# A change to a kernel

A Trainium2 kernel in Tile for eight cores. Each change is traced through the code before it is run; then its result is given, and at the end why.

## The inputs

From the reference program:

~~~python
kernel_name = 'mk_cond_seq_d2_seqx_r2_f8a922'
~~~

The reference program's inputs, by name, type and shape, before any split over the cores:

~~~text
x: bfloat16 [2, 2048, 512]
cond_256: bfloat16 [2, 128]
L0_cond_norm_w: bfloat16 [512, 128]
L0_cond_up_w: bfloat16 [4096, 512]
L0_cond_down_w: bfloat16 [512, 2048]
L1_cond_Wd: bfloat16 [128, 512]
L1_cond_bd: bfloat16 [128]
L1_cond_Wu: bfloat16 [512, 128]
L1_cond_bu: bfloat16 [512]
L1_cond_Wdd: bfloat16 [65536, 128]
L1_cond_bdd: bfloat16 [65536]
L1_cond_Wdu: bfloat16 [65536, 128]
L1_cond_bdu: bfloat16 [65536]
~~~

## The kernel

This version passes the check below.

~~~python
import contextlib
import concourse.bass as bass
import concourse.tile as tile
from concourse import mybir
from concourse.masks import make_identity
from concourse.replica_groups import get_cc_xor_peer_info
_N_CORES = 8
BF = mybir.dt.bfloat16
F32 = mybir.dt.float32
ALU = mybir.AluOpType
ACT = mybir.ActivationFunctionType
AX = mybir.AxisListType
I16 = mybir.dt.int16
ALL = ("core_a", "core_b", "hbm")
def input_shard_spec():
    return {
        "x": ("core_a", ("core_b", "hbm"), None),
        "L1_cond_Wd": (ALL, None),
        "L1_cond_Wu": (ALL, None),
        "L1_cond_Wdd": (ALL, None),
        "L1_cond_bdd": (ALL,),
        "L1_cond_Wdu": (ALL, None),
        "L1_cond_bdu": (ALL,),
    }
def kernel(tc, ins, outs):
    nc = tc.nc
    out = outs[0]
    x, cond = ins["x"], ins["cond_256"]
    norm_w, up_w, down_w = ins["L0_cond_norm_w"], ins["L0_cond_up_w"], ins["L0_cond_down_w"]
    Wd, bd, Wu, bu = ins["L1_cond_Wd"], ins["L1_cond_bd"], ins["L1_cond_Wu"], ins["L1_cond_bu"]
    Wdd, bdd, Wdu, bdu = ins["L1_cond_Wdd"], ins["L1_cond_bdd"], ins["L1_cond_Wdu"], ins["L1_cond_bdu"]
    groups = [list(range(8))]
    batch = nc.vector.partition_id() // 4
    batch_a = nc.scalar.partition_id() // 4
    ET = mybir.EngineType
    with contextlib.ExitStack() as st:
        const = st.enter_context(tc.sbuf_pool(name="const", bufs=1))
        big = st.enter_context(tc.sbuf_pool(name="big", bufs=1))
        wst = st.enter_context(tc.sbuf_pool(name="wst", bufs=2))
        work = st.enter_context(tc.sbuf_pool(name="work", bufs=2))
        ps_up = st.enter_context(tc.psum_pool(name="ps_up", bufs=4))
        ps_t = st.enter_context(tc.psum_pool(name="ps_t", bufs=2))
        ps_d = st.enter_context(tc.psum_pool(name="ps_d", bufs=1))
        ps_m = st.enter_context(tc.psum_pool(name="ps_m", bufs=1))
        st.enter_context(tc.manual_schedule())
        nw = const.tile([128, 4, 128], BF, name="nw")
        nc.sync.dma_start(out=nw[:], in_=norm_w[:, :].rearrange("(k p) c -> p k c", p=128))
        cT = const.tile([128, 2], BF, name="cT")
        nc.gpsimd.dma_start(out=cT[:], in_=cond[:, :].rearrange("b h -> h b"), allow_slow_non_contiguous=True)
        xT = const.tile([128, 4, 512], BF, name="xT")
        up = [big.tile([128, 2, 4, 512], BF, name=f"up{j}", tag=f"ug{j}") for j in range(4)]
        def load_x(h):
            nc.sync.dma_start_transpose(out=xT[:, :, h * 256:h * 256 + 256], in_=x[0][h * 256:h * 256 + 256, :])
        def load_up(j, c0, c1, halves=(1, 0)):
            for half in halves:
                r0 = half * 2048 + j * 512
                nc.sync.dma_start_transpose(out=up[j][:, half, :, c0:c1], in_=up_w[r0 + c0:r0 + c1, :])
        load_x(0)
        load_up(0, 0, 256)
        load_x(1)
        load_up(0, 256, 512)
        load_up(1, 0, 512)
        load_up(2, 0, 512)
        load_up(3, 0, 512)
        dwT = [big.tile([128, 8, 512], BF, name=f"dwT{j}", tag=f"dw{j}") for j in range(2)]
        def load_dw(f0, n):
            nc.sync.dma_start_transpose(out=dwT[f0 // 8][:, f0 % 8:f0 % 8 + n, :],
                                        in_=down_w[:, f0 * 128:(f0 + n) * 128])
        load_dw(0, 8)
        load_dw(8, 4)
        load_dw(12, 4)
        wts = {}
        wts[0] = wst.tile([128, 1, 4096], BF, name="wt")
        wts[1] = wst.tile([128, 1, 4096], BF, name="wt")
        wts[2] = big.tile([128, 1, 4096], BF, name="wt2", tag="ug0")
        wts[3] = big.tile([128, 1, 4096], BF, name="wt3", tag="ug1")
        def load_w(c):
            nc.sync.dma_start_transpose(out=wts[c][:], in_=(Wdd, Wdu)[c // 2][(c % 2) * 4096:(c % 2 + 1) * 4096, :])
        load_w(0)
        load_w(1)
        x_nat = const.tile([128, 4, 512], BF, name="x_nat")
        bu_b = const.tile([128, 512], BF, name="bu_b")
        zero = const.tile([128, 512], BF, name="zero")
        nc.vector.memset(zero[:], 0.0)
        warm = ps_up.tile([128, 512], F32, name="warm", tag="up")
        for _ in range(5):
            nc.tensor.matmul(warm[:], zero[:, 0:128], zero[:], start=True, stop=True)
        gz = const.tile([128, 1], F32, name="gz")
        nc.scalar.activation(gz[:], zero[:, 0:1], ACT.Gelu)
        ones = const.tile([128, 128], F32, name="ones")
        nc.vector.memset(ones[:], 1.0)
        ones_b = const.tile([128, 1], BF, name="ones_b")
        nc.vector.memset(ones_b[:], 1.0)
        mhalf = const.tile([128, 2], F32, name="mhalf")
        nc.vector.memset(mhalf[:], -0.5)
        ident = const.tile([128, 128], BF, name="ident")
        make_identity(nc, ident[:])
        ident_f = const.tile([128, 128], F32, name="ident_f")
        pick = const.tile([128, 1], BF, name="pick")
        nc.vector.tensor_copy(pick[:], zero[:, bass.ds(batch, 1)])
        nc.vector.tensor_copy(ident_f[:], ident[:])
        ps_n = ps_t.tile([128, 4, 128], BF, name="ps_n", tag="t")
        for k in range(4):
            nc.tensor.transpose(ps_n[:, k, :], nw[:, k, :], ident[:])
        nwT = const.tile([128, 4, 128], BF, name="nwT")
        nc.vector.tensor_copy(nwT[:], ps_n[:])
        for _ in range(2):
            nc.tensor.matmul(warm[:], zero[:, 0:128], zero[:], start=True, stop=True)
        ps_s = ps_m.tile([128, 4, 2], F32, name="ps_s", tag="m")
        for k in range(4):
            nc.tensor.matmul(ps_s[:, k, :], nwT[:, k, :], cT[:], start=True, stop=True)
        for _ in range(2):
            nc.tensor.matmul(warm[:], zero[:, 0:128], zero[:], start=True, stop=True)
        sT = const.tile([128, 4], F32, name="sT")
        nc.vector.tensor_scalar_add(sT[:].unsqueeze(2), ps_s[:, :, bass.ds(batch, 1)], 1.0)
        xs0 = const.tile([128, 4, 512], BF, name="xs0")
        xs = const.tile([128, 4, 512], BF, name="xs")
        xsq = const.tile([128, 4, 512], BF, name="xsq")
        rb = {}
        mse = [const.tile([128, 2], F32, name=f"mse{h}") for h in range(2)]
        rstd = [const.tile([128, 2], F32, name=f"rstd{h}") for h in range(2)]
        dgr = [const.tile([128, 2, 128], F32, name=f"dgr{h}") for h in range(2)]
        half_c = [slice(h * 256, h * 256 + 256) for h in range(2)]
        def x_square(h):
            nc.scalar.activation(xsq[:, :, half_c[h]], xT[:, :, half_c[h]], ACT.Square)
        def x_cond(h):
            for k in range(4):
                nc.vector.tensor_scalar_mul(xs0[:, k, half_c[h]], xT[:, k, half_c[h]], sT[:, k:k + 1])
        def x_rms_mm(h):
            ps_r = ps_m.tile([128, 2], F32, name="ps_r", tag="m")
            for i in range(2):
                t = 2 * h + i
                for k in range(4):
                    nc.tensor.matmul(ps_r[:, i:i + 1], xsq[:, k, t * 128:(t + 1) * 128], ones_b[:],
                                     start=(k == 0), stop=(k == 3))
            return ps_r
        def x_rstd(h, ps_r):
            nc.vector.tensor_scalar(mse[h][:], ps_r[:], 1.0 / 512.0, 1e-6, ALU.mult, ALU.add)
            nc.gpsimd.tensor_tensor(rstd[h][:], mse[h][:], mhalf[:], ALU.pow)
            for b in range(2):
                nc.vector.tensor_scalar_mul(dgr[h][:, b, :], ident_f[:], rstd[h][:, b:b + 1])
        def x_bc(h):
            ps_b = ps_t.tile([128, 256], F32, name="ps_b", tag="t")
            nc.tensor.matmul(ps_b[:], ones[:], dgr[h][:].rearrange("p b t -> p (b t)"), start=True, stop=True)
            rb[h] = const.tile([128, 256], F32, name=f"rb{h}")
            nc.scalar.copy(rb[h][:], ps_b[:])
        def x_scaled(h):
            for k in range(4):
                nc.vector.scalar_tensor_tensor(xs[:, k, half_c[h]], xT[:, k, half_c[h]], sT[:, k:k + 1], rb[h][:],
                                               ALU.mult, ALU.mult)
        hb = [big.tile([128, 18, 256], F32, name=f"hb{h}") for h in range(2)]
        mxf = [const.tile([128, 256], F32, name=f"mxf{h}") for h in range(2)]
        SEG = ((0, 8, 0), (8, 14, 1), (14, 16, 2))
        def up_half(ps, half, j, p, h, src):
            for i in range(2):
                c = (2 * p + i) * 128
                for k in range(4):
                    nc.tensor.matmul(ps[:, i, :], up[j][:, half, k, c:c + 128], src[:, k, half_c[h]],
                                     start=(k == 0), stop=(k == 3))
        def up_ps(name):
            return ps_up.tile([128, 2, 256], F32, name=name, tag="up")
        def up_g(j, p, h, src):
            pg = up_ps("pg")
            up_half(pg, 1, j, p, h, src)
            return pg
        def up_v(j, p, h, src):
            pv = up_ps("pv")
            up_half(pv, 0, j, p, h, src)
            return pv
        def gelu(src):
            g = work.tile([128, 2, 256], F32, name="g")
            nc.scalar.activation(g[:], src[:], ACT.Gelu)
            return g
        def h_slots(j, p, h):
            f = j * 4 + 2 * p
            a = f + (f >= 8) + (f >= 14)
            return hb[h][:, a:a + 2, :]
        def absmax(h, a, b, o):
            nc.vector.tensor_reduce(o, hb[h][:, a:b, :].rearrange("p s t -> p t s"), AX.X, ALU.max,
                                    apply_absolute_value=True)
        def maxes(j, p, h):
            if (j, p) == (1, 1):
                absmax(h, 0, 8, hb[h][:, 8, :])
            elif (j, p) == (3, 0):
                absmax(h, 8, 15, hb[h][:, 15, :])
            elif (j, p) == (3, 1):
                absmax(h, 15, 18, mxf[h][:])
        def rbb(h):
            return rb[h][:].unsqueeze(1).to_broadcast([128, 2, 256])
        def gate_unscaled(pg, h):
            g0 = work.tile([128, 2, 256], F32, name="g0")
            nc.vector.tensor_tensor(g0[:], pg[:], rbb(h), ALU.mult)
            return gelu(g0)
        def val_unscaled(pv, g, j, p, h):
            v0 = work.tile([128, 2, 256], F32, name="g0")
            nc.vector.tensor_tensor(v0[:], pv[:], rbb(h), ALU.mult)
            nc.vector.tensor_tensor(h_slots(j, p, h), v0[:], g[:], ALU.mult)
        def blk(j, p, h, act=()):
            g = gelu(up_g(j, p, h, xs))
            pv = up_v(j, p, h, xs)
            for a in act:
                w_abs(*a)
            nc.vector.tensor_tensor(h_slots(j, p, h), pv[:], g[:], ALU.mult)
            maxes(j, p, h)
        x_square(0)
        x_cond(0)
        r0 = x_rms_mm(0)
        pg0 = up_g(0, 0, 0, xs0)
        x_rstd(0, r0)
        x_square(1)
        x_cond(1)
        nat = []
        for name, b_, W_ in (("nat_d", bdd, Wd[:, :].rearrange("n (k p) -> (n k) p", p=128)), ("nat_u", bdu, Wu[:, :])):
            n_ = const.tile([128, 128], BF, name=name)
            nat.append((n_, b_, W_))
        pv0 = up_v(0, 0, 0, xs0)
        x_bc(0)
        pg1 = up_g(0, 0, 1, xs0)
        r1 = x_rms_mm(1)
        g0 = gate_unscaled(pg0, 0)
        x_scaled(0)
        x_rstd(1, r1)
        for n_, b_, W_ in nat:
            nc.gpsimd.dma_start(out=n_[0:64, :], in_=b_[:].rearrange("(k p) -> k p", p=128))
            nc.gpsimd.dma_start(out=n_[64:128, :], in_=W_)
        nat = [n_ for n_, _, _ in nat]
        bd_t = const.tile([128, 1], BF, name="bd_t")
        nc.gpsimd.dma_start(out=bd_t[:], in_=bd[:].unsqueeze(1))
        bd_b = const.tile([128, 128], BF, name="bd_b")
        nc.gpsimd.dma_start(out=bd_b[:], in_=bd[:].unsqueeze(0).to_broadcast([128, 128]))
        pv1 = up_v(0, 0, 1, xs0)
        val_unscaled(pv0, g0, 0, 0, 0)
        pg = up_g(0, 1, 0, xs)
        x_bc(1)
        g1 = gate_unscaled(pg1, 1)
        g = gelu(pg)
        x_scaled(1)
        val_unscaled(pv1, g1, 0, 0, 1)
        pv = up_v(0, 1, 0, xs)
        nc.vector.tensor_tensor(h_slots(0, 1, 0), pv[:], g[:], ALU.mult)
        blk(0, 1, 1)
        sel = const.tile([128, 64, 2], BF, name="sel")
        for b in range(2):
            nc.vector.tensor_copy(sel[0:64, :, b], ident[0:64, 0:64])
            nc.vector.tensor_scalar_mul(sel[64:128, :, b], ident[64:128, 64:128], 10.0)
        def load_after(j, p, h, i):
            nc.gpsimd.tensor_copy(pace[:, i:i + 1], h_slots(j, p, h)[:, 0, 0:1])
            if i < 4:
                nc.gpsimd.dma_start(out=x_nat[:, i, :], in_=x[0][i * 128:(i + 1) * 128, :])
            else:
                nc.gpsimd.dma_start(out=bu_b[:], in_=bu[:].unsqueeze(0).to_broadcast([128, 512]))
        pace = const.tile([128, 5], F32, name="pace")
        blk(1, 0, 0)
        blk(1, 1, 0)
        blk(2, 0, 0)
        load_after(2, 0, 0, 0)
        blk(2, 1, 0)
        load_after(2, 1, 0, 1)
        bd_f = const.tile([128, 1], F32, name="bd_f")
        nc.vector.tensor_copy(bd_f[:], bd_t[:])
        wsum = const.tile([128, 8], F32, name="wsum")
        wq = [big.tile([128, 4, 512], BF, name=f"wq{j}") for j in range(4)]
        wq_j = [w[:].rearrange("p a b -> p (a b)") for w in wq]
        dw_j = [dwT[j // 2][:, (j % 2) * 4:(j % 2) * 4 + 4, :].rearrange("p a b -> p (a b)") for j in range(4)]
        wi = {}
        def w_abs(j, h):
            c = slice(h * 1024, h * 1024 + 1024)
            nc.scalar.activation(wq_j[j][:, c], dw_j[j][:, c], ACT.Abs, accum_out=wsum[:, 2 * j + h:2 * j + h + 1])
        def w_abs_dve(j, h):
            c = slice(h * 1024, h * 1024 + 1024)
            nc.vector.tensor_reduce(wsum[:, 2 * j + h:2 * j + h + 1], dw_j[j][:, c], AX.X, ALU.add,
                                    apply_absolute_value=True)
        def w_round(j):
            wi[j] = wq_j[j].bitcast(I16)
            nc.gpsimd.tensor_scalar(wi[j], dw_j[j], rsw[:], 0.0, ALU.mult, ALU.add)
        def w_clip(j):
            nc.vector.tensor_scalar(wq_j[j], wi[j], 1.0, -1.0, ALU.min, ALU.max)
        wtot = const.tile([128, 1], F32, name="wtot")
        ps_w = ps_m.tile([128, 1], F32, name="ps_w", tag="m")
        sw = const.tile([128, 1], F32, name="sw")
        rsw = const.tile([128, 1], F32, name="rsw")
        def sw_mm():
            nc.tensor.matmul(ps_w[:], ones[:], wtot[:], start=True, stop=True)
        def sw_dve():
            nc.vector.tensor_scalar(sw[:], ps_w[:], 1.0 / (512.0 * 2048.0), 1e-5, ALU.mult, ALU.max)
            nc.vector.reciprocal(rsw[:], sw[:])
        xbu = const.tile([128, 4, 512], F32, name="xbu")
        wsend = const.tile([128, 2, 2, 64], BF, name="wsend")
        every = const.tile([128, 8, 256], BF, name="every")
        pw = ps_d.tile([128, 2, 64, 2], F32, name="pw")
        def matvec(c):
            m, q = c // 2, c % 2
            if q == 0:
                nc.tensor.matmul(pw[:, m].rearrange("p a b -> p (a b)"), nat[m][:],
                                 sel[:].rearrange("p a b -> p (a b)"), start=True, stop=False, skip_group_check=True)
            for i in range(32):
                nc.tensor.matmul(pw[:, m, q * 32 + i, :], wts[c][:, 0, i * 128:(i + 1) * 128], cT[:],
                                 start=False, stop=(q == 1 and i == 31), skip_group_check=True)
        def matvec_out(m):
            for b in range(2):
                if m == 0:
                    o = wsend[:, b, 0, :].rearrange("p (k n) -> p n k", k=4)
                    i_ = pw[:, 0, :, b].rearrange("p (n k) -> p n k", k=4)
                else:
                    o = wsend[:, b, 1, :]
                    i_ = pw[:, 1, :, b]
                nc.vector.tensor_scalar_mul(o, i_, 0.1)
        mxs, dq, qbs, dgs = {}, {}, {}, {}
        def q_tr(h):
            pM = ps_t.tile([128, 2, 128], F32, name="pM", tag="t")
            for b in range(2):
                nc.tensor.transpose(pM[:, b, :], mxf[h][:, b * 128:b * 128 + 128], ident_f[:])
            return pM
        def q_scale(h, pM):
            mx = work.tile([128, 2], F32, name="mx")
            nc.vector.tensor_reduce(mx[:], pM[:], AX.X, ALU.max)
            mxs[h] = const.tile([128, 2], F32, name=f"mxs{h}")
            nc.vector.tensor_scalar(mxs[h][:], mx[:], 1e-5, 1.0 / 127.0, ALU.max, ALU.mult)
            qs = work.tile([128, 2], F32, name="qs")
            nc.vector.reciprocal(qs[:], mxs[h][:])
            dgs[h] = const.tile([128, 2, 128], F32, name=f"dg{h}")
            for b in range(2):
                nc.vector.tensor_scalar_mul(dgs[h][:, b, :], ident_f[:], qs[:, b:b + 1])
        def q_bc(h):
            qbs[h] = ps_t.tile([128, 2, 128], F32, name="qb", tag="t")
            nc.tensor.matmul(qbs[h][:], ones[:], dgs[h][:], start=True, stop=True)
        def q_dequant(h):
            dq[h] = const.tile([128, 2], F32, name=f"dq{h}")
            nc.vector.tensor_scalar_mul(dq[h][:], mxs[h][:], sw[:])
        def dqt(t):
            return dq[t // 2][:, t % 2:t % 2 + 1]
        hqs = [const.tile([128, 16, 128], BF, name=f"hq{t}") for t in range(4)]
        def q_round(t, i):
            a, b, o = SEG[i]
            c = slice(t % 2 * 128, t % 2 * 128 + 128)
            nc.vector.tensor_tensor(hqs[t][:, a:b, :].bitcast(I16), hb[t // 2][:, a + o:b + o, c],
                                    qbs[t // 2][:, t % 2, :].unsqueeze(1).to_broadcast([128, b - a, 128]), ALU.mult)
        def q_clip(t):
            nc.vector.tensor_scalar(hqs[t][:], hqs[t][:].bitcast(I16), 127.0, -128.0, ALU.min, ALU.max)
        yb = [const.tile([128, 512], BF, name=f"yb{t}") for t in range(4)]
        pys = {}
        res = big.tile([128, 4, 512], F32, name="res", tag="dw0")
        def down(t, i0, i1):
            if i0 == 0:
                pys[t] = ps_up.tile([128, 512], F32, name="py", tag="up")
            for f in range(i0, i1):
                nc.tensor.matmul(pys[t][:], hqs[t][:, f, :], wq[f // 4][:, f % 4, :], start=(f == 0), stop=(f == 15))
            if i1 == 16:
                nc.vector.scalar_tensor_tensor(yb[t][:], pys[t][:], dqt(t), x_nat[:, t, :], ALU.mult, ALU.add)
                nc.vector.scalar_tensor_tensor(res[:, t, :], pys[t][:], dqt(t), xbu[:, t, :], ALU.mult, ALU.add)
        wdT = const.tile([128, 4, 128], BF, name="wdT")
        wuT = const.tile([128, 512], BF, name="wuT")
        obs, yTs, dns = {}, {}, {}
        def ad_tr(t):
            pyT = ps_t.tile([128, 4, 128], BF, name="pyT", tag="t")
            for k in range(4):
                nc.tensor.transpose(pyT[:, k, :], yb[t][:, k * 128:(k + 1) * 128], ident[:])
            yTs[t] = work.tile([128, 4, 128], BF, name="yT")
            nc.scalar.copy(yTs[t][:], pyT[:])
        def ad_pd(t):
            pd = ps_m.tile([128, 128], F32, name="pd", tag="m")
            for k in range(4):
                nc.tensor.matmul(pd[:], wdT[:, k, :], yTs[t][:, k, :], start=(k == 0), stop=(k == 3))
            dns[t] = work.tile([128, 128], BF, name="dn")
            nc.scalar.activation(dns[t][:], pd[:], ACT.Relu, bias=bd_f[:])
        def ad_pu(t):
            pu = ps_up.tile([128, 512], F32, name="pu", tag="up")
            nc.tensor.matmul(pu[:], dns[t][:], wuT[:], start=True, stop=True)
            obs[t] = const.tile([128, 512], BF, name=f"ob{t}")
            nc.vector.tensor_tensor(obs[t][:], pu[:], res[:, t, :], ALU.add)
        T = 3
        def tr_prep():
            rdq = const.tile([128, 1], F32, name="rdq")
            nc.vector.reciprocal(rdq[:], dqt(T))
            xr = const.tile([128, 512], BF, name="xr")
            nc.vector.tensor_scalar_mul(xr[:], x_nat[:, T, :], rdq[:])
            br = const.tile([128, 128], BF, name="br")
            nc.vector.tensor_scalar_mul(br[:], bd_b[:], rdq[:])
            return xr, br
        zT = const.tile([128, 4, 128], BF, name="zT")
        obs[T] = const.tile([128, 512], BF, name="ob3")
        def tr_down(u, k, f0=0, f1=16):
            if f0 == 0 and k == 0:
                pys[T, u] = ps_up.tile([128, 4, 64], F32, name="pz", tag="up")
            p = pys[T, u][:, k, :]
            c = slice(k * 128, k * 128 + 128)
            m = slice(u * 64, u * 64 + 64)
            if f0 == 0:
                nc.tensor.matmul(p, xr[:, c], ident[:, m], start=True, stop=False)
            for f in range(f0, f1):
                nc.tensor.matmul(p, wq[f // 4][:, f % 4, c], hqs[T][:, f, m], start=False, stop=(f == 15))
        def tr_copy(u, k0, k1, eng):
            eng(zT[:, k0:k1, u * 64:u * 64 + 64], pys[T, u][:, k0:k1, :])
        dnT = const.tile([128, 128], BF, name="dnT")
        def tr_pd(u):
            m = slice(u * 64, u * 64 + 64)
            pd = ps_m.tile([128, 64], F32, name="pd", tag="m")
            nc.tensor.matmul(pd[:], br[:], ident[:, m], start=True, stop=False)
            for k in range(4):
                nc.tensor.matmul(pd[:], wdT[:, k, :], zT[:, k, m], start=False, stop=(k == 3))
            nc.scalar.activation(dnT[:, m], pd[:], ACT.Relu)
        def tr_pu(u):
            n = u * 64 + 64
            m = slice(u * 64, n)
            pu = ps_up.tile([128, 512], F32, name="pu", tag="up")
            for k in range(4):
                nc.tensor.matmul(pu[0:n, k * 128:k * 128 + 128], zT[:, k, 0:n], ident[:], start=(k == 0), stop=False,
                                 skip_group_check=True)
            nc.tensor.matmul(pu[0:n, :], dnT[:, 0:n], wuT[:], start=False, stop=True, skip_group_check=True)
            nc.vector.scalar_tensor_tensor(obs[T][m, :], pu[m, :], dqt(T)[m, :], bu_b[m, :], ALU.mult, ALU.add)
        blk(3, 0, 0)
        load_after(3, 0, 0, 2)
        blk(3, 1, 0, act=[(0, 0)])
        load_after(3, 1, 0, 3)
        blk(1, 0, 1, act=[(0, 1), (1, 0)])
        load_after(1, 0, 1, 4)
        pM = q_tr(0)
        q_scale(0, pM)
        blk(1, 1, 1, act=[(1, 1), (2, 0)])
        q_bc(0)
        q_round(0, 0)
        w_abs(2, 1)
        blk(2, 0, 1)
        w_abs(3, 0)
        q_round(0, 1)
        q_round(0, 2)
        w_abs_dve(3, 1)
        nc.vector.tensor_reduce(wtot[:], wsum[:], AX.X, ALU.add)
        pg = up_g(2, 1, 1, xs)
        g = gelu(pg)
        sw_mm()
        sw_dve()
        w_round(0)
        w_round(1)
        w_round(2)
        w_round(3)
        load_w(2)
        load_w(3)
        pv = up_v(2, 1, 1, xs)
        nc.vector.tensor_tensor(h_slots(2, 1, 1), pv[:], g[:], ALU.mult)
        q_clip(0)
        blk(3, 0, 1)
        w_clip(0)
        blk(3, 1, 1)
        w_clip(1)
        matvec(0)
        matvec(1)
        matvec_out(0)
        pM = q_tr(1)
        q_scale(1, pM)
        w_clip(2)
        q_dequant(0)
        q_dequant(1)
        down(0, 0, 4)
        q_bc(1)
        w_clip(3)
        for i in range(3):
            q_round(1, i)
        q_clip(1)
        for t in range(3):
            nc.gpsimd.tensor_tensor(xbu[:, t, :], x_nat[:, t, :], bu_b[:], ALU.add)
        down(0, 4, 16)
        matvec(2)
        matvec(3)
        matvec_out(1)
        for t in range(2, 4):
            for i in range(3):
                q_round(t, i)
            q_clip(t)
        xr, br = tr_prep()
        down(1, 0, 6)
        ad_tr(0)
        with tc.collective(replica_groups=groups, shared_outs=[every[:]], sems=1) as cc:
            (recv,) = cc.sems
            inc = cc.remote_dma_broadcast_einops(every[:], wsend[:].rearrange("p b m f -> p (b m f)"), remote_sem=recv,
                                                 repeat="R p f -> S p R f")
            cc.wait_inc(recv, inc, acquire=[every[:]])
        nc.vector.tensor_copy(wdT[:].rearrange("p k (r n) -> p k r n", r=8),
                              every[:, :, bass.ds(batch * 128, 64)].rearrange("p r (k n) -> p k r n", k=4))
        nc.scalar.copy(wuT[:].rearrange("p (r d) -> p r d", r=8), every[:, :, bass.ds(batch_a * 128 + 64, 64)])
        down(1, 6, 16)
        ad_pd(0)
        down(2, 0, 3)
        ad_tr(1)
        ad_pu(0)
        down(2, 3, 6)
        ad_pd(1)
        down(2, 6, 9)
        ad_pu(1)
        down(2, 9, 16)
        tr_down(0, 0)
        ad_tr(2)
        tr_down(0, 1)
        ad_pd(2)
        tr_down(0, 2)
        ad_pu(2)
        tr_down(0, 3)
        tr_copy(0, 0, 4, nc.scalar.copy)
        tr_down(1, 0)
        tr_pd(0)
        tr_down(1, 1)
        tr_pu(0)
        tr_copy(1, 0, 2, nc.scalar.copy)
        tr_down(1, 2)
        tr_copy(1, 2, 3, nc.scalar.copy)
        tr_down(1, 3)
        tr_copy(1, 3, 4, nc.vector.tensor_copy)
        tr_pd(1)
        tr_pu(1)
        gat = [big.tile([128, 7, 512], BF, name=f"gat{t}", tag=f"ug{t}") for t in range(4)]
        rows = out[:, :, :].rearrange("b (r s p) d -> s p (b r) d", r=4, p=128)
        parts = [(t, slice(0, 128)) for t in range(3)] + [(T, slice(0, 64)), (T, slice(64, 128))]
        sem, pieces = {}, []
        for n, (t, m) in enumerate(parts):
            for rs in ((range(1, 4), range(4, 6), range(6, 8)) if n < 4 else
                       (range(1, 3), range(4, 6), range(3, 7, 3), range(7, 8))):
                for r in rs:
                    sem[n, r] = len(pieces)
                pieces.append((n, rs))
        with tc.collective(replica_groups=groups, shared_outs=[g[:] for g in gat], sems=len(pieces)) as cc:
            for arm in tc.SwitchCoreId([ET.Pool, ET.SP], n=128):
                rank = arm.logical % 8
                if rank:
                    peer = get_cc_xor_peer_info(arm.logical, rank)
                    for n, (t, m) in enumerate(parts):
                        cc.remote_dma(gat[t][m, rank - 1, :], obs[t][m, :], remote_sem=cc.sems[sem[n, rank]],
                                      pid=peer.peer_pid, routing_id=peer.peer_routing_id,
                                      dma_engine_mask=peer.peer_dma_mask)
                else:
                    cc.wait_entry_barrier(synchronizes=[g[:] for g in gat])
                    for i, (n, rs) in enumerate(pieces):
                        t, m = parts[n]
                        if rs[0] == 1:
                            nc.sync.dma_start(out=rows[t][m, 0, :], in_=obs[t][m, :])
                        part = gat[t][m, rs[0] - 1:rs[-1]:rs.step, :]
                        inc = sum(get_cc_xor_peer_info(arm.logical | r, r).peer_dma_mask.bit_count() for r in rs)
                        cc.wait_inc(cc.sems[i], inc, acquire=[part])
                        nc.sync.dma_start(out=rows[t][m, rs[0]:rs[-1] + 1:rs.step, :], in_=part)
~~~

## The check

Each version is built for the chip and then run in the instruction-level simulator with its race detector on. The run must end, and the outputs must be finite and agree with the reference within bounds. A version can fail by a data race, a semaphore race, a deadlock, NaN or inf, wrong values, a read of memory that it has not written, or a refusal by the build. The simulator fills memory that was never written with NaN and refuses most reads of bytes that still belong to an earlier tile. Tile gives a tile its slot at its first write; tiles of one tag take their slots in the order in which the code first writes them, while other ready work may be reordered; a deadlock over slots is found when the kernel is built.

## Change 1, to the kernel above

~~~diff
--- before.py
+++ after.py
@@ -56,8 +56,9 @@
                 r0 = half * 2048 + j * 512
                 nc.sync.dma_start_transpose(out=up[j][:, half, :, c0:c1], in_=up_w[r0 + c0:r0 + c1, :])
         load_x(0)
-        load_up(0, 0, 256)
+        load_up(0, 0, 256, (1,))
         load_x(1)
+        load_up(0, 0, 256, (0,))
         load_up(0, 256, 512)
         load_up(1, 0, 512)
         load_up(2, 0, 512)
@@ -137,6 +138,7 @@
         def x_rstd(h, ps_r):
             nc.vector.tensor_scalar(mse[h][:], ps_r[:], 1.0 / 512.0, 1e-6, ALU.mult, ALU.add)
             nc.gpsimd.tensor_tensor(rstd[h][:], mse[h][:], mhalf[:], ALU.pow)
+        def x_diag(h):
             for b in range(2):
                 nc.vector.tensor_scalar_mul(dgr[h][:, b, :], ident_f[:], rstd[h][:, b:b + 1])
         def x_bc(h):
@@ -144,13 +146,13 @@
             nc.tensor.matmul(ps_b[:], ones[:], dgr[h][:].rearrange("p b t -> p (b t)"), start=True, stop=True)
             rb[h] = const.tile([128, 256], F32, name=f"rb{h}")
             nc.scalar.copy(rb[h][:], ps_b[:])
-        def x_scaled(h):
+        def x_scaled(h, eng):
             for k in range(4):
-                nc.vector.scalar_tensor_tensor(xs[:, k, half_c[h]], xT[:, k, half_c[h]], sT[:, k:k + 1], rb[h][:],
-                                               ALU.mult, ALU.mult)
-        hb = [big.tile([128, 18, 256], F32, name=f"hb{h}") for h in range(2)]
+                eng.scalar_tensor_tensor(xs[:, k, half_c[h]], xT[:, k, half_c[h]], sT[:, k:k + 1], rb[h][:],
+                                         ALU.mult, ALU.mult)
+        hb = [big.tile([128, 19, 256], F32, name=f"hb{h}") for h in range(2)]
         mxf = [const.tile([128, 256], F32, name=f"mxf{h}") for h in range(2)]
-        SEG = ((0, 8, 0), (8, 14, 1), (14, 16, 2))
+        SEG = ((0, 4, 0), (4, 8, 1), (8, 14, 2), (14, 16, 3))
         def up_half(ps, half, j, p, h, src):
             for i in range(2):
                 c = (2 * p + i) * 128
@@ -173,18 +175,20 @@
             return g
         def h_slots(j, p, h):
             f = j * 4 + 2 * p
-            a = f + (f >= 8) + (f >= 14)
+            a = f + (f >= 4) + (f >= 8) + (f >= 14)
             return hb[h][:, a:a + 2, :]
         def absmax(h, a, b, o):
             nc.vector.tensor_reduce(o, hb[h][:, a:b, :].rearrange("p s t -> p t s"), AX.X, ALU.max,
                                     apply_absolute_value=True)
         def maxes(j, p, h):
-            if (j, p) == (1, 1):
-                absmax(h, 0, 8, hb[h][:, 8, :])
+            if (j, p) == (0, 1):
+                absmax(h, 0, 4, hb[h][:, 4, :])
+            elif (j, p) == (1, 1):
+                absmax(h, 4, 9, hb[h][:, 9, :])
             elif (j, p) == (3, 0):
-                absmax(h, 8, 15, hb[h][:, 15, :])
+                absmax(h, 9, 16, hb[h][:, 16, :])
             elif (j, p) == (3, 1):
-                absmax(h, 15, 18, mxf[h][:])
+                absmax(h, 16, 19, mxf[h][:])
         def rbb(h):
             return rb[h][:].unsqueeze(1).to_broadcast([128, 2, 256])
         def gate_unscaled(pg, h):
@@ -195,49 +199,50 @@
             v0 = work.tile([128, 2, 256], F32, name="g0")
             nc.vector.tensor_tensor(v0[:], pv[:], rbb(h), ALU.mult)
             nc.vector.tensor_tensor(h_slots(j, p, h), v0[:], g[:], ALU.mult)
-        def blk(j, p, h, act=()):
+        def blk_pe(j, p, h, act=()):
             g = gelu(up_g(j, p, h, xs))
             pv = up_v(j, p, h, xs)
             for a in act:
-                w_abs(*a)
+                a()
             nc.vector.tensor_tensor(h_slots(j, p, h), pv[:], g[:], ALU.mult)
+        def blk(j, p, h, act=()):
+            blk_pe(j, p, h, act)
             maxes(j, p, h)
+        nat = [const.tile([128, 128], BF, name=n) for n in ("nat_d", "nat_u")]
         x_square(0)
         x_cond(0)
         r0 = x_rms_mm(0)
-        pg0 = up_g(0, 0, 0, xs0)
         x_rstd(0, r0)
         x_square(1)
         x_cond(1)
-        nat = []
-        for name, b_, W_ in (("nat_d", bdd, Wd[:, :].rearrange("n (k p) -> (n k) p", p=128)), ("nat_u", bdu, Wu[:, :])):
-            n_ = const.tile([128, 128], BF, name=name)
-            nat.append((n_, b_, W_))
-        pv0 = up_v(0, 0, 0, xs0)
-        x_bc(0)
+        pg0 = up_g(0, 0, 0, xs0)
+        x_diag(0)
         pg1 = up_g(0, 0, 1, xs0)
         r1 = x_rms_mm(1)
+        x_rstd(1, r1)
+        x_bc(0)
+        x_diag(1)
+        pv0 = up_v(0, 0, 0, xs0)
         g0 = gate_unscaled(pg0, 0)
-        x_scaled(0)
-        x_rstd(1, r1)
-        for n_, b_, W_ in nat:
+        x_bc(1)
+        x_scaled(0, nc.vector)
+        pv1 = up_v(0, 0, 1, xs0)
+        x_scaled(1, nc.gpsimd)
+        g1 = gate_unscaled(pg1, 1)
+        val_unscaled(pv0, g0, 0, 0, 0)
+        for n_, b_, W_ in ((nat[0], bdd, Wd[:, :].rearrange("n (k p) -> (n k) p", p=128)), (nat[1], bdu, Wu[:, :])):
             nc.gpsimd.dma_start(out=n_[0:64, :], in_=b_[:].rearrange("(k p) -> k p", p=128))
             nc.gpsimd.dma_start(out=n_[64:128, :], in_=W_)
-        nat = [n_ for n_, _, _ in nat]
         bd_t = const.tile([128, 1], BF, name="bd_t")
         nc.gpsimd.dma_start(out=bd_t[:], in_=bd[:].unsqueeze(1))
         bd_b = const.tile([128, 128], BF, name="bd_b")
         nc.gpsimd.dma_start(out=bd_b[:], in_=bd[:].unsqueeze(0).to_broadcast([128, 128]))
-        pv1 = up_v(0, 0, 1, xs0)
-        val_unscaled(pv0, g0, 0, 0, 0)
         pg = up_g(0, 1, 0, xs)
-        x_bc(1)
-        g1 = gate_unscaled(pg1, 1)
         g = gelu(pg)
-        x_scaled(1)
         val_unscaled(pv1, g1, 0, 0, 1)
         pv = up_v(0, 1, 0, xs)
         nc.vector.tensor_tensor(h_slots(0, 1, 0), pv[:], g[:], ALU.mult)
+        maxes(0, 1, 0)
         blk(0, 1, 1)
         sel = const.tile([128, 64, 2], BF, name="sel")
         for b in range(2):
@@ -251,11 +256,13 @@
                 nc.gpsimd.dma_start(out=bu_b[:], in_=bu[:].unsqueeze(0).to_broadcast([128, 512]))
         pace = const.tile([128, 5], F32, name="pace")
         blk(1, 0, 0)
+        load_after(1, 0, 0, 4)
         blk(1, 1, 0)
+        load_after(1, 1, 0, 0)
         blk(2, 0, 0)
-        load_after(2, 0, 0, 0)
+        load_after(2, 0, 0, 1)
         blk(2, 1, 0)
-        load_after(2, 1, 0, 1)
+        load_after(2, 1, 0, 2)
         bd_f = const.tile([128, 1], F32, name="bd_f")
         nc.vector.tensor_copy(bd_f[:], bd_t[:])
         wsum = const.tile([128, 8], F32, name="wsum")
@@ -273,6 +280,9 @@
         def w_round(j):
             wi[j] = wq_j[j].bitcast(I16)
             nc.gpsimd.tensor_scalar(wi[j], dw_j[j], rsw[:], 0.0, ALU.mult, ALU.add)
+        def w_round_act(j):
+            wi[j] = wq_j[j].bitcast(I16)
+            nc.scalar.activation(wi[j], dw_j[j], ACT.Copy, scale=rsw[:])
         def w_clip(j):
             nc.vector.tensor_scalar(wq_j[j], wi[j], 1.0, -1.0, ALU.min, ALU.max)
         wtot = const.tile([128, 1], F32, name="wtot")
@@ -322,19 +332,21 @@
             for b in range(2):
                 nc.vector.tensor_scalar_mul(dgs[h][:, b, :], ident_f[:], qs[:, b:b + 1])
         def q_bc(h):
-            qbs[h] = ps_t.tile([128, 2, 128], F32, name="qb", tag="t")
-            nc.tensor.matmul(qbs[h][:], ones[:], dgs[h][:], start=True, stop=True)
+            ps_q = ps_t.tile([128, 2, 128], F32, name="ps_q", tag="t")
+            nc.tensor.matmul(ps_q[:], ones[:], dgs[h][:], start=True, stop=True)
+            qbs[h] = const.tile([128, 2, 128], F32, name=f"qb{h}")
+            nc.scalar.copy(qbs[h][:], ps_q[:])
         def q_dequant(h):
             dq[h] = const.tile([128, 2], F32, name=f"dq{h}")
             nc.vector.tensor_scalar_mul(dq[h][:], mxs[h][:], sw[:])
         def dqt(t):
             return dq[t // 2][:, t % 2:t % 2 + 1]
         hqs = [const.tile([128, 16, 128], BF, name=f"hq{t}") for t in range(4)]
-        def q_round(t, i):
+        def q_round(t, i, eng):
             a, b, o = SEG[i]
             c = slice(t % 2 * 128, t % 2 * 128 + 128)
-            nc.vector.tensor_tensor(hqs[t][:, a:b, :].bitcast(I16), hb[t // 2][:, a + o:b + o, c],
-                                    qbs[t // 2][:, t % 2, :].unsqueeze(1).to_broadcast([128, b - a, 128]), ALU.mult)
+            eng.tensor_tensor(hqs[t][:, a:b, :].bitcast(I16), hb[t // 2][:, a + o:b + o, c],
+                              qbs[t // 2][:, t % 2, :].unsqueeze(1).to_broadcast([128, b - a, 128]), ALU.mult)
         def q_clip(t):
             nc.vector.tensor_scalar(hqs[t][:], hqs[t][:].bitcast(I16), 127.0, -128.0, ALU.min, ALU.max)
         yb = [const.tile([128, 512], BF, name=f"yb{t}") for t in range(4)]
@@ -408,65 +420,62 @@
                                  skip_group_check=True)
             nc.tensor.matmul(pu[0:n, :], dnT[:, 0:n], wuT[:], start=False, stop=True, skip_group_check=True)
             nc.vector.scalar_tensor_tensor(obs[T][m, :], pu[m, :], dqt(T)[m, :], bu_b[m, :], ALU.mult, ALU.add)
-        blk(3, 0, 0)
-        load_after(3, 0, 0, 2)
-        blk(3, 1, 0, act=[(0, 0)])
-        load_after(3, 1, 0, 3)
-        blk(1, 0, 1, act=[(0, 1), (1, 0)])
-        load_after(1, 0, 1, 4)
+        def abs_(j, h):
+            return lambda: w_abs(j, h)
+        blk(3, 0, 0, [abs_(0, 0)])
+        load_after(3, 0, 0, 3)
+        blk(3, 1, 0, [abs_(0, 1), abs_(1, 0)])
+        for t in range(3):
+            nc.gpsimd.tensor_tensor(xbu[:, t, :], x_nat[:, t, :], bu_b[:], ALU.add)
+        blk(1, 0, 1, [abs_(1, 1), abs_(2, 0)])
         pM = q_tr(0)
         q_scale(0, pM)
-        blk(1, 1, 1, act=[(1, 1), (2, 0)])
+        blk(1, 1, 1, [abs_(2, 1), abs_(3, 0), abs_(3, 1)])
         q_bc(0)
-        q_round(0, 0)
-        w_abs(2, 1)
-        blk(2, 0, 1)
-        w_abs(3, 0)
-        q_round(0, 1)
-        q_round(0, 2)
-        w_abs_dve(3, 1)
         nc.vector.tensor_reduce(wtot[:], wsum[:], AX.X, ALU.add)
-        pg = up_g(2, 1, 1, xs)
+        pg = up_g(2, 0, 1, xs)
         g = gelu(pg)
         sw_mm()
         sw_dve()
         w_round(0)
-        w_round(1)
+        w_round_act(1)
+        pv = up_v(2, 0, 1, xs)
+        nc.vector.tensor_tensor(h_slots(2, 0, 1), pv[:], g[:], ALU.mult)
+        for i in range(4):
+            q_round(0, i, nc.gpsimd)
+        blk(2, 1, 1, [lambda: w_round_act(3)])
+        w_clip(0)
         w_round(2)
-        w_round(3)
         load_w(2)
         load_w(3)
-        pv = up_v(2, 1, 1, xs)
-        nc.vector.tensor_tensor(h_slots(2, 1, 1), pv[:], g[:], ALU.mult)
+        blk(3, 0, 1)
+        w_clip(1)
         q_clip(0)
-        blk(3, 0, 1)
-        w_clip(0)
         blk(3, 1, 1)
-        w_clip(1)
         matvec(0)
         matvec(1)
-        matvec_out(0)
         pM = q_tr(1)
         q_scale(1, pM)
         w_clip(2)
+        down(0, 0, 6)
+        q_bc(1)
+        w_clip(3)
         q_dequant(0)
         q_dequant(1)
-        down(0, 0, 4)
-        q_bc(1)
-        w_clip(3)
-        for i in range(3):
-            q_round(1, i)
+        matvec_out(0)
+        for i in range(4):
+            q_round(3, i, nc.gpsimd)
+        for i in range(4):
+            q_round(1, i, nc.vector)
         q_clip(1)
-        for t in range(3):
-            nc.gpsimd.tensor_tensor(xbu[:, t, :], x_nat[:, t, :], bu_b[:], ALU.add)
-        down(0, 4, 16)
+        down(0, 6, 16)
         matvec(2)
         matvec(3)
         matvec_out(1)
-        for t in range(2, 4):
-            for i in range(3):
-                q_round(t, i)
-            q_clip(t)
+        for i in range(4):
+            q_round(2, i, nc.vector)
+        q_clip(2)
+        q_clip(3)
         xr, br = tr_prep()
         down(1, 0, 6)
         ad_tr(0)
~~~

### Trace

1. The diff in order.
 - `load_up(0, 0, 256)` is split into halves (1,) and (0,) around `load_x(1)`. It touches `up[0]` and the SP queue.
 - `x_rstd` loses its diagonal loop to the new `x_diag`, which touches `dgr`.
 - `x_scaled` takes an engine. `hb` grows from 18 to 19 slots. `SEG`, `h_slots` and `maxes` are renumbered.
 - `blk` is split into `blk_pe` and `blk`, and `act` now holds callables.
 - The prologue is reordered: `pg0`, `pg1`, `pv0`, `pv1` (tag `up`), `ps_r` (tag `m`), `ps_b` (tag `t`), `g` and `g0` in `work`. `nat` is allocated earlier.
 - `load_after` calls move, touching `x_nat`, `bu_b` and `pace`.
 - `w_round_act` is new, on ScalarE. `q_bc` copies its PSUM result to a new const `qb{h}`. `q_round` takes an engine.
 - The middle section is reordered: `w_abs`, `wtot`, `w_round`, `w_clip`, `xbu`, `down`, `matvec_out`.

2. Slot map of `hb`. With `a = f + (f >= 4) + (f >= 8) + (f >= 14)`: f=0 gives 0, f=2 gives 2, f=4 gives 5, f=6 gives 7, f=8 gives 10, f=10 gives 12, f=12 gives 14, f=14 gives 17. Data sits in 0-3, 5-8, 10-15 and 17-18; maxima go to 4, 9 and 16. `absmax(h, 0, 4)` writes 4; `absmax(h, 4, 9)` covers 4 and 5-8; `absmax(h, 9, 16)` covers 9 and 10-15; `absmax(h, 16, 19)` covers 16-18. `SEG` reads 0-3, 5-8, 10-15 and 17-18. Slots and readers agree.

3. Is any max taken before its slots are written? For h=0, `val_unscaled(pv0, g0, 0, 0, 0)`, then the (0,1,0) product, then the added `maxes(0, 1, 0)`. For h=1, `val_unscaled(pv1, g1, 0, 0, 1)` precedes `blk(0, 1, 1)`, which calls `maxes`. The hand-written (2,0,1) block has no `maxes`, and (2,0) matches no branch anyway. Its slots 10-11 are written before `blk(3, 0, 1)` takes the max. All four maxima occur for each half.

4. Prologue names. `rb[0]` is made in `x_bc(0)`, before `gate_unscaled(pg0, 0)` and `x_scaled(0, nc.vector)`. `rb[1]` is made in `x_bc(1)`, before `x_scaled(1, nc.gpsimd)` and `gate_unscaled(pg1, 1)`. `x_diag(h)` follows `x_rstd(h, ...)` and precedes `x_bc(h)` for both halves. `up[0]` half 1, columns 0-255, arrives in the first load and half 0 in the load after `load_x(1)`; both are issued before `up_g` and `up_v` read them. All transposes stay on SP, so there is still one transposing stream; the Trainium skill's DMA page warns only about two.

5. Do prologue slots form a cycle?
 - `ps_up` has four: `warm`, `pg0`, `pg1`, `pv0`, then `pv1` in warm's slot. `warm` has no later access. The next `pg` needs `pg0`, already read by `gate_unscaled(pg0, 0)`; `pv` needs `pg1`, read earlier too.
 - `ps_m` has one: `ps_s` is read into `sT`; `r0` is read by `x_rstd(0, r0)` before `r1`; `r1` is read before `ps_w`.
 - `work` tag `g` has two: the third tile, `g = gelu(pg)`, needs the first, whose reader `val_unscaled(pv0, g0, ...)` stands above it. Tag `g0` takes gate 0, gate 1, v0, v0; gate 0 is read by its gelu before v0 is written.
 No tile waits on a reader that comes after its own first write.

6. Is the Pool work legal in memory? `eng.scalar_tensor_tensor(xs, xT, sT[:, k:k + 1], rb[h][:])` has only SBUF operands; `rb` is a const copy. The Trainium skill's GPSIMD page forbids PSUM to this engine. `q_round(0, i, nc.gpsimd)` would break that with the old `qbs`, which was a PSUM tile. The new `q_bc` writes `ps_q`, then `nc.scalar.copy(qbs[h][:], ps_q[:])` into const, so Pool reads SBUF. Pool already converts float to I16 in `w_round`. The skill does not list `scalar_tensor_tensor` for Pool or exclude it; a pointer scalar on Pool already appears in `w_round`.

7. `w_round_act`: `nc.scalar.activation(wi[j], dw_j[j], ACT.Copy, scale=rsw[:])`. The output is an int16 view in SBUF, so the narrow-write PSUM rule does not apply, and a `[128,1]` scale pointer is a documented operand. Rounding to I16 on ScalarE is not described; scaled weights are small and only land in {-1,0,1} after `w_clip`, so only a different conversion rule would alter values.

8. Weight chain. `abs_` calls cover (0,0), (0,1), (1,0), (1,1), (2,0), (2,1), (3,0), (3,1): all eight columns of `wsum` before `wtot`. Then `sw_mm` and `sw_dve` write `rsw` before `w_round(0)`, `w_round_act(1)`, `w_round_act(3)` and `w_round(2)`. Each `w_abs` scratch write into `wq_j[j]` precedes its rounding. `w_clip(0)`, (1), (2), (3) each follow their rounding, so `wi[j]` exists. The late closure `lambda: w_round_act(3)` has a constant argument. Closed.

9. Activation chain. `q_bc(0)` precedes `q_round(0, ...)`, then `q_clip(0)`, then `down(0, 0, 6)`. The latter reads `wq[0]` and `wq[1]` for f=0-5, clipped above it. `down(0, 6, 16)` needs `wq[2]` and `wq[3]`: both clipped. `q_bc(1)` precedes `q_round(3, i, nc.gpsimd)` and the t=2 rounds, which use `qbs[1]`. `q_clip(3)` comes after t=3 rounding and before `tr_down`. `q_dequant` follows `sw_dve` and `q_scale(1, pM)`.

10. Loads. `load_after` indices are now 4, 0, 1, 2, 3: `bu_b` and all `x_nat` columns. `xbu` for t=0-2 reads columns loaded at indices 0-2 and `bu_b`, all issued earlier. `pace` is declared before the first call.

11. Large tags. `wt2` (`ug0`) waits for `up[0]`, last read in `blk(0, 1, 1)`. `wt3` (`ug1`) waits for `up[1]`, last read in `blk(1, 1, 1)`. Both stand before `load_w(2)`. `res` (`dw0`) is first written at the end of `down(0, 6, 16)`, after `w_round(0)` and `w_round_act(1)` read `dwT[0]`. `matvec_out(0)` moved but still precedes `matvec(2)`, whose start flag clears only bits, not the m=0 data.

12. Space, in bytes per partition with 32-byte padding.
 - const: nw through nwT 13728; sT 32; xs0, xs, xsq 12288; mse and rstd 128; dgr, rb, mxf 6144; nat 512; bd_t, bd_b, sel, pace, bd_f, wsum 640; three scalars 96; xbu 8192; wsend 512; every 4096; mxs 64; dgs 2048; dq 64; hqs 16384; yb 4096; wdT and wuT 2048; obs 4096; zT 1024; dnT 256; rdq, xr, br 1312; new qb 2048. Sum 79808.
 - big: ug 32768; dw 16384; hb 2 × 19456 = 38912; wq 16384. Sum 104448.
 - wst 16384. work: g and g0 8192; mx and qs 128; yT 2048; dn 512. Sum 10880.
 The total is 211520. The skill's SBUF page gives about 208 KiB, leaving about 1,300. It fits, narrowly; the earlier version stood 4096 lower.

13. Weighing. No order, slot or index fault remains. The riskiest new access is Pool's read of `qbs`, closed by `nc.scalar.copy(qbs[h][:], ps_q[:])`. Residual doubt lies in the margin of about 1,300 bytes and builder acceptance of the new Pool and ScalarE forms. The forecast is a pass.

Verdict before the run: it passes the check (chance of passing: 82 in 100).

### Result

The version was refused by the build.

~~~text
ValueError: I-304: Engine Pool is invalid for TensorScalarPtr instruction. Must be DVE. A scalar_tensor_tensor runs only on the Vector engine (DVE), and the compiler refuses the program. Use nc.vector.scalar_tensor_tensor
~~~

## Trying a fix

The message refuses a `scalar_tensor_tensor` on Pool: it is a TensorScalarPtr form that only DVE may run. Change 1 gave `x_scaled` an `eng` argument and calls `x_scaled(1, nc.gpsimd)`, so `eng.scalar_tensor_tensor` emits four of them on Pool, one per `k`. That call sets the refusal off; `x_scaled(0, nc.vector)` is legal. Step 6 checked only the memory and argued from the pointer scalar in `w_round`, which is a `tensor_scalar` and passed before. The other printed Pool calls are `tensor_tensor`, `tensor_scalar` and `tensor_copy`. The repair puts half 1 on DVE. Splitting it on Pool into two instructions would need an fp32 intermediate in scarce space, or would round `xs0` to BF before the second product and change values.

~~~diff
--- before.py
+++ after.py
@@ -228,5 +228,5 @@
         x_scaled(0, nc.vector)
         pv1 = up_v(0, 0, 1, xs0)
-        x_scaled(1, nc.gpsimd)
+        x_scaled(1, nc.vector)
         g1 = gate_unscaled(pg1, 1)
         val_unscaled(pv0, g0, 0, 0, 0)
~~~

All `scalar_tensor_tensor` calls now run on DVE with the original arithmetic. DVE computes `xs` for half 1 after `rb[1]`, whose inputs `x_diag(1)` and `x_bc(1)` stand earlier, so no cycle appears. No tile is added. What remains are faults the refusal may have hidden: the 211520 bytes of step 12 against about 208 KiB, the ScalarE rounding in `w_round_act`, and Pool's `q_round`. Their printed operands and orders look sound, so a pass is expected. Chance of passing: 85 in 100.

The patched version was refused by the build.

~~~text
(TensorTensor: I-641)Source Kernel "test_kernel:timed_kernel"File "kernel.py",line 348 [ERROR] [NCC_EBIR028] Integer TensorTensor operation mult requires matching dtypes for all operands, got in0=float32 in1=float32 out=int16 - All operands of an integer TensorTensor operation on Pool must have the same dtype. Shift operations are the exception where in1 (shift amount) must be uint32.
~~~

### A second try, on top of the first

The first fault is gone: the `scalar_tensor_tensor` refusal does not return, and a second one that it hid now shows. NCC_EBIR028 refuses a Pool TensorTensor mult with in0=float32, in1=float32, out=int16; an integer one needs one dtype throughout. That is `q_round`: `hb` and `qbs` are F32 and the output is `hqs[t][:, a:b, :].bitcast(I16)`. Change 1 made it `eng.tensor_tensor` and passes `nc.gpsimd` for t=0 and t=3, four segments each. The other Pool `tensor_tensor` calls, the `pow` and the `xbu` add, write F32, and `w_round` is a `tensor_scalar`. Both calls have to run on DVE, where this F32-to-I16 form passed before and still serves t=1 and t=2. A Pool product in F32 would need a further converting instruction per segment.

~~~diff
--- before.py
+++ after.py
@@ -443,5 +443,5 @@
         nc.vector.tensor_tensor(h_slots(2, 0, 1), pv[:], g[:], ALU.mult)
         for i in range(4):
-            q_round(0, i, nc.gpsimd)
+            q_round(0, i, nc.vector)
         blk(2, 1, 1, [lambda: w_round_act(3)])
         w_clip(0)
@@ -465,5 +465,5 @@
         matvec_out(0)
         for i in range(4):
-            q_round(3, i, nc.gpsimd)
+            q_round(3, i, nc.vector)
         for i in range(4):
             q_round(1, i, nc.vector)
~~~

No integer TensorTensor is left on Pool. On DVE, the t=0 rounds wait for `qb0`, which ScalarE copies before `gelu(pg)`, and the t=3 rounds for `qb1`; neither source waits for these rounds, so no cycle appears. Tiles and values stay as they were. Doubt rests on what may still be hidden: the int16 output of `w_round_act` on ScalarE, and the margin of about 1,300 bytes of step 12. A pass remains more likely. Chance of passing: 84 in 100.

The patched version passed the check.

The pass shows that both refusals are gone, the margin in space suffices, and `w_round_act` builds and agrees within bounds; the patched version was not run on a chip. The patch cures both faults but gives up every move of work to Pool through `eng`. The second forecast's "neither source waits for these rounds" is false: `q_bc(1)` follows `down(0, 0, 6)`, which needs the t=0 rounds. Its own rounds come later, hence no cycle. The first try's list of the other printed Pool calls leaves out the `nc.gpsimd.dma_start` calls; the list holds for the compute calls only.

## Why change 1 failed

Two rules about Pool decide the case, and both come from the build's messages: `scalar_tensor_tensor` runs only on DVE, and an integer Pool `tensor_tensor` needs one dtype for all operands, shifts excepted. Memory plays no part in either; the operands are in SBUF. In the passing kernel both instructions were written with `nc.vector`, which kept them clear of these rules. Call order, slots and values have no bearing on either refusal.

On a chip. The build refuses this version, so no program exists and nothing reaches a chip.

The trace in hindsight. Step 6 went wrong twice, each time by taking `w_round` as evidence for a different instruction. `w_round` calls `nc.gpsimd.tensor_scalar`, one tensor input with the pointer `rsw[:]` and the immediate 0.0. It therefore supports neither `scalar_tensor_tensor`, which takes two tensors and a scalar, nor a `tensor_tensor` with an int16 output, for which the step wrote "Pool already converts float to I16 in `w_round`."

Pool's earlier `tensor_tensor` calls, in `x_rstd` and for `xbu`, wrote F32, so they did not cover `q_round` either. That left both new pairings without support, and step 13 reduced them to a residual doubt about builder acceptance at 82.

Step 13 ranked Pool's read of `qbs` as the riskiest new access and called it closed by the copy into SBUF. The copy settles where the operand lies, not whether Pool accepts the instruction with those dtypes.

Step 4's clause that the DMA page of the Trainium skill warns only about two transposing streams is also false: the page warns as well of a transpose in flight beside remote writes. That has no part in either refusal.

Step 12's figures do add up to 211520 against about 208 KiB. The patched version adds no tile to them.

To carry over. When a change passes an engine as a parameter, check each instruction that it calls against that engine, with its dtypes: Pool is refused `scalar_tensor_tensor` and, shifts excepted, an integer `tensor_tensor` whose operands differ in dtype, such as the float32-to-int16 mult here, and a passing `tensor_scalar` there is no evidence for either.
